# A change to a kernel

A Trainium2 kernel in raw Bass for eight cores. Each change is traced through the code before it is run; then its result is given, and at the end why.

## The inputs

From the reference program:

~~~python
kernel_name = 'mk_prb_d1_jaxref_2048_f175f1'
def setup_inputs(seed: int = 0):
    np.random.seed(seed)
    _w = jnp.asarray
    def _L0_attn_setup():
        import jax, jax.numpy as jnp
        import numpy as np
        D_MODEL = 2048
        D_INNER = 4096
        LN_EPS = 1e-05
        key = jax.random.key(seed)
        k1, k2, k3, k4 = jax.random.split(key, 4)
        B, S = (2, 4096)
        x = jax.random.normal(k1, (B, S, D_MODEL), dtype=jnp.float32)
        gamma = jnp.ones((D_MODEL,), dtype=jnp.float32)
        beta = jnp.zeros((D_MODEL,), dtype=jnp.float32)
        W_in = jax.random.normal(k2, (2 * D_INNER, D_MODEL), dtype=jnp.float32) * 0.02
        W_out = jax.random.normal(k3, (D_MODEL, D_INNER), dtype=jnp.float32) * 0.02
        dt_min, dt_max = (0.001, 0.1)
        dt = jax.random.uniform(k4, (D_INNER,), dtype=jnp.float32) * (dt_max - dt_min) + dt_min
        return {'x': x, 'gamma': gamma, 'beta': beta, 'W_in': W_in, 'W_out': W_out, 'dt': dt}
    _L0_attn_in = _L0_attn_setup()
    def _L0_ffn_setup():
        import jax, jax.numpy as jnp
        import numpy as np
        ZERO_POINT = 128.0
        def _dequant(wq, scale):
            return (wq.astype(jnp.float32) - ZERO_POINT) * scale[:, None]
        key = jax.random.key(seed)
        ks = jax.random.split(key, 7)
        H, I = (2048, 8192)
        B, S = (2, 2048)
        hidden_state = jax.random.normal(ks[0], (B, S, H), dtype=jnp.float32)
        gate_w = jax.random.randint(ks[1], (I, H), 0, 256, dtype=jnp.int32)
        up_w = jax.random.randint(ks[2], (I, H), 0, 256, dtype=jnp.int32)
        down_w = jax.random.randint(ks[3], (H, I), 0, 256, dtype=jnp.int32)
        gate_scale = jax.random.uniform(ks[4], (I,), dtype=jnp.float32) * 0.02
        up_scale = jax.random.uniform(ks[5], (I,), dtype=jnp.float32) * 0.02
        down_scale = jax.random.uniform(ks[6], (H,), dtype=jnp.float32) * 0.02
        return {'hidden_state': hidden_state, 'gate_w': gate_w, 'gate_scale': gate_scale, 'up_w': up_w, 'up_scale': up_scale, 'down_w': down_w, 'down_scale': down_scale}
    _L0_ffn_in = _L0_ffn_setup()
    _d = {
        "L0_attn_x": _L0_attn_in["x"],
        "L0_attn_gamma": _L0_attn_in["gamma"],
        "L0_attn_beta": _L0_attn_in["beta"],
        "L0_attn_W_in": _L0_attn_in["W_in"],
        "L0_attn_W_out": _L0_attn_in["W_out"],
        "L0_attn_dt": _L0_attn_in["dt"],
        "L0_ffn_gate_w": _L0_ffn_in["gate_w"],
        "L0_ffn_gate_scale": _L0_ffn_in["gate_scale"],
        "L0_ffn_up_w": _L0_ffn_in["up_w"],
        "L0_ffn_up_scale": _L0_ffn_in["up_scale"],
        "L0_ffn_down_w": _L0_ffn_in["down_w"],
        "L0_ffn_down_scale": _L0_ffn_in["down_scale"],
    }
    _x0 = _d["L0_attn_x"]
    _d["L0_attn_x"] = jax.random.normal(jax.random.fold_in(jax.random.key(seed), 1), (16, 2048, 2048), dtype=_x0.dtype)
    del _x0
    return _d
~~~

## The kernel

This version passes the check below. Parts that the changes do not touch are left out, as marked.

~~~python
import numpy as np
from contextlib import ExitStack
import concourse.bass as bass
import concourse.mybir as mybir
import concourse.bass_utils as _bu
from concourse.bass_utils import run_bass_kernel_spmd
_orig_run_command = _bu.run_command
def _run_command_ldwopt(argv, **kwargs):
    argv = [a.replace("--enable-ldw-opt=false", "--enable-ldw-opt=true")
            if isinstance(a, str) else a for a in argv]
    return _orig_run_command(argv, **kwargs)
if _bu.run_command is not _run_command_ldwopt:
    _bu.run_command = _run_command_ldwopt
F32 = mybir.dt.float32
BF16 = mybir.dt.bfloat16
I32 = mybir.dt.int32
AF = mybir.ActivationFunctionType
ALU = mybir.AluOpType
AX = mybir.AxisListType
D = 2048
DI = 4096
II = 8192
TPC = 4096
TILE = 1024
NT = TPC // TILE
EPS = 1e-5
H = 512
BANK = {5: 0, 3: 0, 6: 0, 2: 1, 4: 1, 7: 1, 1: 2}
FIRST = (2, 5, 1)
ORDER = (2, 5, 1, 4, 3, 7, 6)
R_W = 7
R_RAW = 3
SEQ = []
# ... lines 34 to 45 left out
NG = len(SEQ)
GI = {g: i for i, g in enumerate(SEQ)}
PROD = []
# ... lines 49 to 59 left out
NM = len(PROD)
STEPS = []
# ... lines 62 to 69 left out
IDX = {pm: i + 1 for i, pm in enumerate(PROD)}
UNITS = [g for g in SEQ if g[0] in "zgpu" or g[2] % 2 == 0]
NU = len(UNITS)
ND = sum(g[0] == "d" for g in UNITS)
D_OF = {u: sum(g[0] == "d" for g in UNITS[:u]) for u in range(NU)}
def loaded(t, u):
    kind, _, hc = UNITS[u]
    return kind == "d" and (t > 1 or (t == 1 and hc < 4))
def stored(t, u):
    kind, _, hc = UNITS[u]
    return kind == "d" and ((t == 0 and hc < 4) or (t == 1 and hc >= 4))
def both_groups(u):
    gi = GI[UNITS[u]]
    return sorted([(gi, m) for m in ORDER] + [(gi + 1, m) for m in ORDER], key=IDX.get)
def slots_of(t):
    out = []
    for u, (kind, n, hc) in enumerate(UNITS):
        gi = GI[(kind, n, hc)]
        for j, m in enumerate(ORDER):
            if loaded(t, u):
                out.append((u, both_groups(u)[2 * j:2 * j + 2], j))
            elif kind in "bd":
                out.append((u, [(gi, m), (gi + 1, m)], j))
            else:
                out.append((u, [(gi, m)], j))
    return sorted(out, key=lambda x: IDX[x[1][0]])
SLOTS = [s + (t,) for t in range(NT) for s in slots_of(t)]
NSLOT = len(SLOTS) // NT
SLOT_OF = {(t,) + pm: (place, h) for _, pms, place, t in SLOTS for h, pm in enumerate(pms)}
FREE, S_BEFORE, V_UPTO, A_UPTO, S_UPTO = [], [], [], [], []
PIECE = {}
# ... lines 101 to 109 left out
    elif _pms[0][1] in (3, 4):
# ... lines 111 to 121 left out
FORMED = [(t, u) for t in range(NT) for u in range(NU) if not loaded(t, u)]
F_OF = {tu: f for f, tu in enumerate(FORMED)}
U_SLOTS = {}
for _n, _s in enumerate(SLOTS):
    U_SLOTS.setdefault((_s[3], _s[0]), []).append(_n)
U_FIRST = {tu: min(ns) for tu, ns in U_SLOTS.items()}
U_LAST = {tu: max(ns) for tu, ns in U_SLOTS.items()}
INT_UPTO = []
# ... lines 130 to 133 left out
def counts(kinds):
    out, n = [], 0
    for g in SEQ:
        n += g[0] in kinds
        out.append(n)
    return out
N_AC = counts("zgpu")
N_L = counts("bd")
N_D = counts("d")
N_ZP = counts("zp")
N_O = counts("gubd")
N_GU = counts("gu")
N_G = counts("g")
FIRST_LOAD = {}
for _n, _s in enumerate(SLOTS):
    if loaded(_s[3], _s[0]):
        FIRST_LOAD.setdefault(_s[3], _n)
def upto(table, G):
    t, gi = divmod(G, NG)
    return table[-1] * t + table[gi]
def kind_of(G):
    return SEQ[G % NG][0]
def mdone(G, m):
    t, gi = divmod(G, NG)
    return t * NM + IDX[(gi, m)]
def build():
    nc = bass.Bass("TRN2", target_bir_lowering=False)
    x_td = nc.dram_tensor("x_td", [TPC, D], F32, kind="ExternalInput")
    x_dt = nc.dram_tensor("x_dt", [D, TILE], F32, kind="ExternalInput")
    x_ln = nc.dram_tensor("x_ln", [NT - 1, 32, 128, 512], F32, kind="ExternalInput")
    w_a = nc.dram_tensor("w_a", [32, 128, 4096], F32, kind="ExternalInput")
    w_b = nc.dram_tensor("w_b", [16, 128, 4096], F32, kind="ExternalInput")
    w_c = nc.dram_tensor("w_c", [64, 128, 4096], I32, kind="ExternalInput")
    w_d = nc.dram_tensor("w_d", [32, 128, 4096], I32, kind="ExternalInput")
    gamma_pm = nc.dram_tensor("gamma_pm", [128, 16], F32, kind="ExternalInput")
    beta_pm = nc.dram_tensor("beta_pm", [128, 16], F32, kind="ExternalInput")
    sg_pm = nc.dram_tensor("sg_pm", [128, 64], F32, kind="ExternalInput")
    su_pm = nc.dram_tensor("su_pm", [128, 64], F32, kind="ExternalInput")
    sd_pm = nc.dram_tensor("sd_pm", [128, 16], F32, kind="ExternalInput")
    dt_pm = nc.dram_tensor("dt_pm", [128, 32], F32, kind="ExternalInput")
    out_dt = nc.dram_tensor("out_dt", [D, TPC], F32, kind="ExternalOutput")
    w_scr = nc.dram_tensor("w_scr", [ND, 128, 14, H], BF16)
    x_scr = nc.dram_tensor("x_scr", [NT, 2, 4, 128, 4096], BF16)
    base_scr = nc.dram_tensor("base_scr", [NT, 16, 128, TILE], F32)
    rows_scr = nc.dram_tensor("rows_scr", [NT, 4, 3, 2, 128], F32)
    st = ExitStack()
    with st:
        def sem(name):
            return st.enter_context(nc.semaphore(name))
        def sems(name, n):
            return [sem(f"{name}{j}") for j in range(n)]
        def sb(name, shape, dt_):
            return st.enter_context(nc.sbuf_tensor(name, shape, dt_))
# ... lines 187 to 198 left out
        a_rows = sem("a_rows")
        a_rs = sem("a_rs")
        v_mu = sem("v_mu")
        p_mu = sem("p_mu")
# ... lines 203 to 205 left out
        a_aff = sem("a_aff")
        g_stg = sem("g_stg")
        g_base = sem("g_base")
        s_st = sem("s_st")
        v_bst = sem("v_bst")
# ... lines 211 to 234 left out
        g_u = sem("g_u")
        v_v = sem("v_v")
        a_v = sem("a_v")
        a_y2 = sem("a_y2")
        a_x2 = sem("a_x2")
        v_y2 = sem("v_y2")
        v_x2 = sem("v_x2")
        v_y3 = sem("v_y3")
        v_x3 = sem("v_x3")
        g_a = sem("g_a")
        a_sg = sem("a_sg")
        v_clip = sem("v_clip")
# ... lines 247 to 255 left out
        X = sb("X", [128, 7 * 4096], BF16)
        acc = sb("acc", [128, 16 * TILE], F32)
        hop = sb("hop", [128, 4 * 7 * H], BF16)
        W = sb("W", [128, R_W * 1024], BF16)
        raw = sb("raw", [128, R_RAW * 4096], BF16)
        T = sb("T", [128, 4 * H], F32)
        sgb = sb("sgb", [128, 4 * H], BF16)
        LN = sb("LN", [128, 2304], F32)
        psx = st.enter_context(nc.psum_tensor("psx", [128, H], F32))
        ps = [st.enter_context(nc.psum_tensor(f"ps{s}", [128, 3 * H], F32)) for s in range(2)]
        ln_row = LN[:, 0:768]
        ln_x = LN[:, 768:1280]
        ln_n = LN[:, 1280:1792]
        ln_o = [LN[:, 1792:2048].bitcast(BF16), LN[:, 2048:2304].bitcast(BF16)]
        st_buf = LN[:, 768:1792]
        bst = LN[:, 1792:1984]
        mv = LN[:, 1984:2000]
        st3 = LN[:, 2000:2024]
        ve = LN[:, 2024:2032]
        nt_ = LN[:, 2032:2040]
        def xt_chunk(c):
            src = X[:, c * 4096:(c + 1) * 4096] if c < 7 else hop[:, 0:4096]
            return src.bitcast(F32)
        x2t = [hop[:, 0:4096].bitcast(F32), hop[:, 4096:8192].bitcast(F32)]
        rs_row = hop[:, 10240:14336].bitcast(F32)
        stage = [LN[:, 512:768].bitcast(BF16), LN[:, 2048:2304].bitcast(BF16)]
        mup = LN[0:96, 0:512].bitcast(BF16)
        mu96 = sgb[:, 1024:1792]
        frac = LN[:, 2040:2041].bitcast(BF16)[:, 0:1]
        ident = sgb[:, 512:640]
        ones = sgb[:, 640:768]
        sp3 = [sgb[:, 768 + 32 * i:768 + 32 * i + 24] for i in range(3)]
        rem = sgb[:, 864:912].bitcast(F32)
        dsp = [sgb[:, 912 + 2 * i:914 + 2 * i] for i in range(3)]
        row_t = LN[0:24, 2048:2176]
        ident_n = LN[:, 0:64].bitcast(BF16)
        ones_n = LN[:, 64:128].bitcast(BF16)
        sp3_n = [LN[:, 128 + 16 * i:144 + 16 * i].bitcast(BF16)[:, 0:24] for i in range(3)]
        rem_n = LN[:, 176:200]
        def srow(r, h):
            j = 2 * r + h
            return ps[j // 3][:, (j % 3) * H:(j % 3 + 1) * H]
        def half(buf, h):
            return buf.rearrange("p (k n) -> p k n", k=2)[:, :, h * H:(h + 1) * H]
        def piece0(i):
            return i // 4, i // 2 % 2, i % 2
        def both(row):
            return row.unsqueeze(1).broadcast_to([128, 2, H])
        XB = (2, 6, 7, 5)
        def xsum(m, c):
            return 4 * (1, 4, 3, 7, 6).index(m) + c + 1
        def xop(m, kt, n=1):
            return X[:, (m - 1) * 4096 + kt * H:(m - 1) * 4096 + (kt + n) * H]
        def hopm(q, m):
            o = (q * 7 + m - 1) * H
            return hop[:, o:o + H]
        def bank(G, m):
            b = BANK[m]
            return ps[G % 2][:, b * H:(b + 1) * H]
        def tmp(G, j):
            o = ((G % 2) * 2 + j) * H
            return T[:, o:o + H]
        def accq(hc, r, c):
            o = (hc + 8 * r) * TILE + c * H
            return acc[:, o:o + H]
        def blk4(j):
            return sgb[:, j * H:(j + 1) * H]
        def wslot(N):
            place = SLOTS[N][2]
            return W[:, place * 1024:(place + 1) * 1024]
        def rawb(f, b):
            o = (f % R_RAW) * 4096 + b * 1024
            return raw[:, o:o + 1024]
        def pair_of(G):
            return upto(N_GU, G) - (kind_of(G) in "gu")
        def pe(e):
            e.wait_ge(g_id, 2)
# ... lines 333 to 339 left out
            for r in range(3):
                for c in range(8):
                    for i in range(3):
                        mm = e.matmul(srow(r, c // 4)[:, (c % 4) * 128:(c % 4 + 1) * 128],
                                      sp3[i][:, r * 8 + c:r * 8 + c + 1].broadcast_to([128, 128]), ident,
                                      start=(i == 0), stop=(i == 2), skip_group_check=True)
# ... lines 346 to 355 left out
            def turn_rows(t):
                e.wait_ge(g_id, 2 * t + 4)
                e.wait_ge(v_sp, t + 2)
                for i in range(3):
                    mm = e.matmul(psx[0:24, 0:128], sp3_n[i], ident_n, start=(i == 0), stop=(i == 2),
                                  skip_group_check=True)
                mm.then_inc(p_rows, 1)
            for t in range(NT):
                for gi, m, k0, k1 in STEPS:
                    kind, n, hc = SEQ[gi]
                    G = NG * t + gi
                    nk = 8 if kind in "zgpu" else 4
                    if kind == "z" and n == 15 and m == 2 and t + 1 < NT:
                        turn_rows(t)
# ... lines 370 to 396 left out
                    elif m == 1 and G >= 2:
                        e.wait_ge(v_v, G - 1)
                    elif m == 4:
                        e.wait_ge(a_s2, G + 1)
                    elif m == 3 and kind in "zgpu":
                        e.wait_ge(v_u, upto(N_AC, G))
                    elif m == 3:
                        e.wait_ge(a_s5, upto(N_L, G))
                    elif m == 7 and kind in "zp":
                        e.wait_ge(a_y2, upto(N_ZP, G))
                    elif m == 7:
                        e.wait_ge(v_y2, upto(N_O, G))
                    elif m == 6 and kind in "zp":
                        e.wait_ge(a_x2, upto(N_ZP, G))
                    elif m == 6:
                        e.wait_ge(v_x2, upto(N_O, G))
                    w0 = ring * 1024 + part * H
                    if t == 0 and kind == "b" and n == 0 and m in (4, 3):
# ... lines 415 to 418 left out
                    for kt in range(k0, k1):
                        mov = xop(m, kt) if kind in "zgpu" else hopm(kt, m)
                        mm = e.matmul(bank(G, m), W[:, w0 + kt * 128:w0 + (kt + 1) * 128], mov,
                                      start=(kt == 0 and m in FIRST), stop=(kt == nk - 1),
# ... lines 423 to 425 left out
        def sp(e):
# ... lines 427 to 430 left out
            for kp in range(8):
                for k in (kp, kp + 8):
                    e.dma_start(acc[:, k * TILE:(k + 1) * TILE],
                                x_dt[k * 128:(k + 1) * 128, :]).then_inc(s_xd[kp], 16)
            def store_rows(t):
                e.wait_ge(a_rows, t)
                for r in range(3):
                    e.dma_start(rows_scr[t][:, r].rearrange("s h n -> h s n"),
                                row_t[r * 8:(r + 1) * 8, :]).then_inc(s_rows, 16)
            def store_piece(i):
                kp, k2, h = piece0(i)
                e.wait_ge(g_stg, i + 1)
                e.dma_start(x_scr[0, 1][2 * k2 + h][:, kp * H:(kp + 1) * H], stage[i % 2]).then_inc(s_stg[i % 2], 16)
            for i in range(16):
                store_piece(i)
            def store_slot(N):
                u, pms, place, _ = SLOTS[N]
                e.wait_ge(v_fill, V_UPTO[N])
                e.wait_ge(a_fill, A_UPTO[N])
                i, j = (both_groups(u).index(pm) for pm in pms)
                e.dma_start(w_scr[D_OF[u]][:, i:j + 1:j - i],
                            wslot(N).rearrange("p (h n) -> p h n", h=2)).then_inc(s_wst[place], 16)
            def load_slot(N):
                u, pms, place, _ = SLOTS[N]
                e.wait_ge(p_m, FREE[N])
                if S_BEFORE[N]:
                    e.wait_ge(s_wst[place], 16 * S_BEFORE[N])
                i = both_groups(u).index(pms[0])
                e.dma_start(wslot(N).rearrange("p (h n) -> p h n", h=2),
                            w_scr[D_OF[u]][:, i:i + 2]).then_inc(s_wl[place], 16)
            X_AT = {(1, 2): 0, (1, 1): 1, (1, 3): 2, (2, 2): 3, (3, 2): 4, (3, 1): 5, (4, 2): 6, (4, 1): 7}
            def load_x(t, which, last, i):
                j = (0, 3, 2, 1)[i // 2]
                m, k = XB[j], i % 2
                e.wait_ge(p_m, mdone(last, m))
                e.dma_start(xop(m, 4 * k, 4), x_scr[t, which][j][:, k * 2048:(k + 1) * 2048]).then_inc(s_x[j], 16)
            def store_out(t, hc):
                e.wait_ge(g_a, 2 * upto(N_L, NG * t + GI[("d", 7, hc)]))
                for r in range(2):
                    k = hc + 8 * r
                    e.dma_start(out_dt[k * 128:(k + 1) * 128, t * TILE:(t + 1) * TILE],
                                acc[:, k * TILE:(k + 1) * TILE]).then_inc(s_ost[hc], 16)
            def load_base(t, hc):
                e.wait_ge(s_ost[hc], 32 * t)
                for r in range(2):
                    k = hc + 8 * r
                    e.dma_start(acc[:, k * TILE:(k + 1) * TILE], base_scr[t, k]).then_inc(s_base[hc], 16)
            def load_stat(t, i):
                if i:
                    e.wait_ge(v_bst, 32 * (t + 1) + 2 * i)
                r0 = (t + 1) * TILE + (i // 2) * 128
                e.dma_start(st_buf, x_td[r0:r0 + 128, (i % 2) * 1024:(i % 2 + 1) * 1024]).then_inc(s_st, 16)
            def load_ln(t, c):
                LU = 32 * t + c
                e.wait_ge(s_lb, 32 * LU)
                if c % 8 == 0:
                    e.wait_ge(g_n2, LU)
                    e.dma_start(ln_row, rows_scr[t + 1, c // 8].rearrange("r h n -> (r h n)")
                                .partition_broadcast(128)).then_inc(s_lnx, 16)
                e.dma_start(ln_x, x_ln[t, c]).then_inc(s_lnx, 16)
            def store_ln(t, c, which):
                sbk, kp = divmod(c, 8)
                e.wait_ge(a_lo[which], 32 * t + c + 1)
                o = kp * H + sbk * 128
                e.dma_start(x_scr[t + 1, which][:, :, o:o + 128].rearrange("j p n -> p j n"),
                            ln_o[which].rearrange("p (j n) -> p j n", j=4)).then_inc(s_lo[which], 16)
            def store_base(t, c):
                sbk, kp = divmod(c, 8)
                e.wait_ge(g_lb, 32 * t + c + 1)
                dst = base_scr[t + 1].rearrange("(k2 k) p (h s n) -> k p k2 h s n", k2=2, h=2, s=4)
                src = ln_x.rearrange("p (k h n) -> p k h n", k=2, h=2)
                for k2 in range(2):
                    e.dma_start(dst[kp, :, k2, :, sbk, :], src[:, k2]).then_inc(s_lb, 16)
            def gi_of(kind, n):
                return 2 * n + (kind == "g")
            nxt_st = nxt_ld = 0
            for t in range(NT):
                more = t + 1 < NT
                for i, (gi, m) in enumerate(PROD):
                    kind, n, hc = SEQ[gi]
                    while nxt_ld < len(SLOTS) and FREE[nxt_ld] <= NM * t + i:
                        u, _, _, tl = SLOTS[nxt_ld]
                        if loaded(tl, u):
                            if nxt_ld == FIRST_LOAD[tl]:
                                for r in range(R_W):
                                    e.wait_ge(s_wst[r], 16 * max(S_UPTO[x] for x in range(tl * NSLOT)
                                                                 if SLOTS[x][2] == r))
                            load_slot(nxt_ld)
                        nxt_ld += 1
                    while nxt_st < len(SLOTS) and FREE[nxt_st] + 3 <= NM * t + i:
                        u, _, _, tl = SLOTS[nxt_st]
                        if stored(tl, u):
                            store_slot(nxt_st)
                        nxt_st += 1
                    if t == 0 and i < 16:
                        store_piece(16 + i)
                    if kind == "b" and n == 3 and (hc, m) in X_AT:
                        if t == 0 and (hc, m) == (1, 2):
                            for j in range(2):
                                e.wait_ge(s_stg[j], 16 * 16)
                        load_x(t, 1, NG * t + GI[("g", 15, 0)], X_AT[hc, m])
                    elif kind == "d" and n == 7 and more and (hc, m) in X_AT:
                        if (hc, m) == (1, 2):
                            e.wait_ge(s_lo[0], 16 * 32 * (t + 1))
                            e.wait_ge(s_lo[1], 16 * 32 * (t + 1))
                            e.wait_ge(s_lb, 32 * 32 * (t + 1))
                        load_x(t + 1, 0, NG * t + GI[("u", 31, 0)], X_AT[hc, m])
                    if m == 2:
# ... lines 539 to 547 left out
                        if kind == "d" and n == 7:
                            if not more and hc >= 2:
                                store_out(t, hc - 2)
                            elif more and hc >= 4:
# ... lines 552 to 570 left out
        def pool(e):
            def load_raw(f):
                t, u = FORMED[f]
                kind, n, hc = UNITS[u]
                if f >= R_RAW:
                    tp, up = FORMED[f - R_RAW]
                    e.wait_ge(v_fill, V_UPTO[U_LAST[tp, up]])
                    e.wait_ge(a_fill, A_UPTO[U_LAST[tp, up]])
                if kind in "zg":
                    src = w_a[2 * n + (kind == "g")]
                elif kind in "pu":
                    src = w_c[2 * n + (kind == "u")]
                elif kind == "b":
                    src = w_b[4 * n + hc // 2]
                else:
                    src = w_d[4 * n + hc // 2]
                r = f % R_RAW
                e.dma_start(raw[:, r * 4096:(r + 1) * 4096], src).then_inc(s_raw[r], 16)
            def identity(n, to, ones):
                e.memset(ones, 1.0).then_inc(g_id, 1)
                e.wait_ge(g_id, 2 * n + 1)
                e.affine_select(to, ones, [[-1, 128]], ALU.is_equal, 0.0, base=0,
                                channel_multiplier=1).then_inc(g_id, 1)
# ... lines 594 to 598 left out
            def ln_part1(t, c):
                LU = 32 * t + c
# ... lines 601 to 607 left out
                e.wait_ge(g_sub, LU + 1)
                e.tensor_tensor(n2, n2, rs.unsqueeze(1).broadcast_to([128, 2, 256]), ALU.mult).then_inc(g_n1, 1)
                e.wait_ge(g_n1, LU + 1)
                e.tensor_tensor(ln_x, ln_x, ln_n, ALU.add).then_inc(g_lb, 1)
            def ln_part2(t, c):
                LU = 32 * t + c
                n2 = ln_n.rearrange("p (k n) -> p k n", k=2)
                e.wait_ge(a_lo[1], LU + 1)
                e.tensor_tensor(n2, n2, ln_row[:, 512:768].unsqueeze(1).broadcast_to([128, 2, 256]),
                                ALU.mult).then_inc(g_n2, 1)
            def start_piece(i):
                kp, k2, h = piece0(i)
                x = acc[:, (kp + 8 * k2) * TILE + h * H:(kp + 8 * k2) * TILE + (h + 1) * H]
                e.wait_ge(a_rs, 4)
                e.wait_ge(v_sub, 2 * kp + h + 1)
                if i >= 2:
                    e.wait_ge(s_stg[i % 2], 16 * (i // 2))
                e.tensor_tensor(stage[i % 2], x, rs_row[:, h * H:(h + 1) * H], ALU.mult).then_inc(g_stg, 1)
                e.wait_ge(v_xr, 2 * kp + h + 1)
                e.wait_ge(g_stg, i + 1)
                e.tensor_tensor(x, x, rs_row[:, TILE + h * H:TILE + (h + 1) * H], ALU.mult).then_inc(g_base, 1)
            for i in range(16):
                start_piece(i)
            nxt = R_RAW
            for t in range(NT):
                more = t + 1 < NT
                for i, (gi, m) in enumerate(PROD):
                    kind, n, hc = SEQ[gi]
                    G = NG * t + gi
                    while nxt < len(FORMED):
                        tp, up = FORMED[nxt - R_RAW]
                        if FREE[U_LAST[tp, up]] + 2 > NM * t + i:
                            break
                        if (kind, n) in (("b", 3), ("d", 7)) and hc < 3 and UNITS[FORMED[nxt][1]][0] in "zgpu":
                            break
                        load_raw(nxt)
                        nxt += 1
                    if t == 0 and i < 16:
                        start_piece(16 + i)
                    if m == 3 and kind == "z" and n == 12 and more:
                        if t == 0:
                            e.wait_ge(p_m, mdone(GI[("b", 0, 7)], 3))
                        identity(t + 1, ident_n, ones_n)
                    elif m == 2 and kind == "p" and more and n:
                        ln_part1(t, n)
                    elif m == 2 and kind == "u" and more and n == 0:
                        ln_part1(t, 0)
                        ln_part2(t, 0)
                    elif m == 2 and kind == "u" and more:
                        ln_part2(t, n)
                    elif m == 5 and kind in "bd":
                        e.wait_ge(a_s5, upto(N_L, G))
                        e.tensor_tensor(tmp(G, 0), tmp(G, 0), tmp(G, 1), ALU.add).then_inc(g_u, 1)
                    elif m in (7, 6) and kind in "bd":
                        if kind == "b":
                            e.wait_ge(v_v, G + 1)
                            v0 = v1 = tmp(G, 1)
                        else:
                            e.wait_ge(a_v, 2 * upto(N_D, G))
                            v0, v1 = tmp(G, 0), tmp(G, 1)
                        if m == 7:
                            e.wait_ge(v_y3, G + 1)
                            a, v = accq(hc, 0, 0), v0
                        else:
                            e.wait_ge(v_x3, G + 1)
                            a, v = accq(hc, 1, 1), v1
                        e.tensor_tensor(a, a, v, ALU.add).then_inc(g_a, 1)
        def act(e):
            e.dma_start(dtw[:, :], dt_pm[:, :]).then_inc(s_dtl, 16)
            for c in range(1, 8, 2):
                e.dma_start(xt_chunk(c), x_td[c * 128:(c + 1) * 128, :]).then_inc(s_xt[c], 16)
            e.wait_ge(v_dt, 2)
            e.activation(dtw[:, :], dtw[:, :], AF.Exp, bias=dts[:, 2:3], scale=-1.0).then_inc(a_dt, 1)
            def root(n):
                e.wait_ge(v_var, n + 1)
                t3 = st3[:, 8:16] if n % 2 == 0 else st3[:, 16:24]
                e.activation(t3, ve[:, :], AF.Sqrt).then_inc(a_sqrt, 1)
            root(0)
            root(1)
            e.wait_ge(s_cst, 80)
            e.wait_ge(p_rows, 1)
            for one in range(2):
                for h in range(2):
                    o = one * TILE + h * H
                    e.activation(rs_row[:, o:o + H], srow(1, h), AF.Copy, bias=float(one)).then_inc(a_rs, 1)
            for kp in range(8):
                for h in range(2):
                    e.wait_ge(v_xr, 2 * kp + h + 1)
                    for k2 in range(2):
                        k = kp + 8 * k2
                        o = k2 * TILE + h * H
                        e.activation(xop(XB[2 * k2 + h], kp), x2t[kp % 2][:, o:o + H], AF.Identity,
                                     bias=bet[:, k:k + 1], scale=gam[:, k:k + 1]).then_inc(a_aff, 1)
                if kp in (1, 3):
                    h = kp // 2
                    e.wait_ge(p_mu, h + 1)
                    e.activation(mup[:, h * H:(h + 1) * H], psx[0:96, :], AF.Copy).then_inc(a_mu, 1)
            def ln_cast(t, c):
                LU = 32 * t + c
                e.wait_ge(g_n1, LU + 1)
                if LU:
                    e.wait_ge(s_lo[1], 16 * LU)
                e.activation(ln_o[1], ln_n, AF.Copy).then_inc(a_lo[1], 1)
            def ln_affine(t, c):
                LU = 32 * t + c
                e.wait_ge(g_n2, LU + 1)
                if LU:
                    e.wait_ge(s_lo[0], 16 * LU)
                for k2 in range(2):
                    k = c % 8 + 8 * k2
                    ins = e.activation(ln_o[0][:, k2 * 256:(k2 + 1) * 256], ln_n[:, k2 * 256:(k2 + 1) * 256],
                                       AF.Identity, bias=bet[:, k:k + 1], scale=gam[:, k:k + 1])
                ins.then_inc(a_lo[0], 1)
            nf = 0
            nc_ = 0
            def a_fills(upto_m):
                nonlocal nf
                while nf < len(SLOTS) and FREE[nf] <= upto_m:
                    u, pms, _, t = SLOTS[nf]
                    if not loaded(t, u) and pms[0][1] in (3, 4):
                        piece(nf, t, u, pms[0][1])
                    nf += 1
            def piece(N, t, u, m):
                f = F_OF[(t, u)]
                e.wait_ge(s_raw[f % R_RAW], 16 * (f // R_RAW + 1))
                if FREE[N]:
                    e.wait_ge(p_m, FREE[N])
                if S_BEFORE[N]:
                    e.wait_ge(s_wst[SLOTS[N][2]], 16 * S_BEFORE[N])
                src = rawb(f, 0 if m == 3 else 3)
                dst = wslot(N)
                if UNITS[u][0] in "zgb":
                    e.activation(dst, src, AF.Copy).then_inc(a_fill, 1)
                else:
                    e.wait_ge(a_conv, 2 * INT_UPTO[f])
                    e.activation(dst, src, AF.Copy, bias=-128.0 if m == 3 else 128.0).then_inc(a_fill, 1)
            def conv(upto_m):
                nonlocal nc_
                while nc_ < len(FORMED):
                    t, u = FORMED[nc_]
                    if FREE[U_FIRST[t, u]] - 1 > upto_m:
                        break
                    if UNITS[u][0] in "pud":
                        e.wait_ge(s_raw[nc_ % R_RAW], 16 * (nc_ // R_RAW + 1))
                        for b in (3, 1):
                            e.activation(rawb(nc_, b), rawb(nc_, b), AF.Copy, bias=-256.0).then_inc(a_conv, 1)
                    nc_ += 1
            for t in range(NT):
                for i, (gi, m) in enumerate(PROD):
                    kind, n, hc = SEQ[gi]
                    G = NG * t + gi
                    P = pair_of(G) if kind in "zgpu" else 0
                    s0 = 1.0 if kind == "z" else sgc[:, n:n + 1]
                    s1 = 1.0 if kind == "z" else sgc[:, n + 32:n + 33]
                    sd0, sd1 = sdc[:, hc:hc + 1], sdc[:, hc + 8:hc + 9]
                    if m == 2:
                        if G >= 2 and kind_of(G - 2) in "gu":
                            e.wait_ge(v_h, 7 * upto(N_GU, G - 2))
                        elif G >= 2 and kind_of(G - 2) in "bd":
                            e.wait_ge(g_a, 2 * upto(N_L, G - 2))
                        elif G >= 2:
                            e.wait_ge(a_sg, 2 * upto(N_ZP, G - 2))
                        e.wait_ge(p_m, mdone(G, 2))
                        e.activation(tmp(G, 0), bank(G, 2), AF.Copy).then_inc(a_s2, 1)
                    elif m == 5 and kind in "bd":
                        e.wait_ge(p_m, mdone(G, 5))
                        e.activation(tmp(G, 1), bank(G, 5), AF.Copy).then_inc(a_s5, 1)
                    elif m == 7 and kind == "d":
                        e.wait_ge(v_v, G + 1)
                        e.activation(tmp(G, 0), tmp(G, 1), AF.Copy, scale=sd0).then_inc(a_v, 1)
                        e.wait_ge(a_v, 2 * upto(N_D, G) - 1)
                        e.activation(tmp(G, 1), tmp(G, 1), AF.Copy, scale=sd1).then_inc(a_v, 1)
                    elif m == 4 and kind in "zp":
                        e.wait_ge(v_h, 7 * P)
                        e.wait_ge(p_m, mdone(G, 4))
                        e.activation(blk4(1), bank(G, 4), AF.Silu, scale=s1).then_inc(a_y2, 1)
                    elif m == 3 and kind in "zp":
                        e.wait_ge(p_m, mdone(G, 3))
# ... lines 786 to 792 left out
                    elif kind == "g" and m in (4, 3, 7, 6):
                        if m == 4:
                            e.wait_ge(v_y2, upto(N_O, G))
                            buf = hopm(n % 4, 7)
                        elif m == 3:
                            e.wait_ge(v_x2, upto(N_O, G))
                            buf = hopm(n % 4, 6)
                        elif m == 7:
                            e.wait_ge(v_clip, 2 * upto(N_G, G) - 1)
                            buf = tmp(G, 1)
                        else:
                            e.wait_ge(v_clip, 2 * upto(N_G, G))
                            buf = tmp(G, 0)
                        e.activation(buf, buf, AF.Silu).then_inc(a_sc, 1)
                    if kind == "g" and m == 3 and n in (12, 13) and t + 1 < NT:
                        root(2 * (t + 1) + n - 12)
                    elif kind == "z" and m == 1 and n == 15 and t + 1 < NT:
                        e.wait_ge(p_rows, t + 2)
                        e.activation(row_t, psx[0:24, 0:128], AF.Copy).then_inc(a_rows, 1)
                    elif kind == "p" and m == 3 and n and t + 1 < NT:
                        ln_cast(t, n)
                    elif kind == "u" and m == 3 and t + 1 < NT:
                        if n == 0:
                            ln_cast(t, 0)
                        ln_affine(t, n)
                    conv(NM * t + i)
                    a_fills(NM * t + i)
        def dve(e):
            def newton(rsb, veb):
                e.reciprocal(rsb, rsb)
                e.drain()
                e.tensor_mul(nt_[:, :], rsb, rsb)
                e.drain()
                e.tensor_mul(nt_[:, :], nt_[:, :], veb)
                e.drain()
                e.tensor_scalar(nt_[:, :], nt_[:, :], -0.5, 1.5, ALU.mult, ALU.add)
                e.drain()
                e.tensor_mul(rsb, rsb, nt_[:, :])
                e.drain()
# ... lines 832 to 834 left out
            def stats1(n):
                e.wait_ge(v_bst, 32 * (n + 1))
                for c in range(8):
                    e.bn_aggr(mv[:, 2 * c:2 * c + 2], bst[:, c * 24:(c + 1) * 24])
                e.drain()
                e.tensor_scalar(ve[:, :], var, EPS, None, ALU.add).then_inc(v_var, 1)
            def stats2(n):
                e.wait_ge(a_sqrt, 2 * n + 1)
                newton(rs_, ve[:, :])
                e.tensor_mul(ve[:, :], rs_, rs_)
                e.drain()
                e.tensor_mul(ve[:, :], ve[:, :], var)
                e.drain()
                e.tensor_scalar(ve[:, :], ve[:, :], EPS, None, ALU.add).then_inc(v_var, 1)
            def stats3(n):
                e.wait_ge(a_sqrt, 2 * n + 2)
                newton(r2_, ve[:, :])
                e.tensor_copy(mu_, mean)
            def split(parts, left, src):
                e.drain()
                e.tensor_copy(parts[0], src)
                e.drain()
                e.tensor_tensor(left, src, parts[0], ALU.subtract)
                e.drain()
                e.tensor_copy(parts[1], left)
                e.drain()
                e.tensor_tensor(left, left, parts[1], ALU.subtract)
                e.drain()
                return e.tensor_copy(parts[2], left)
# ... lines 864 to 875 left out
            e.drain()
            e.tensor_scalar(dtw[:, :], dtw[:, :], dts[:, 3:4], None, ALU.mult)
            for c in range(8):
                e.wait_ge(s_xt[c], 16)
# ... lines 880 to 892 left out
            nfill = 0
            def fills(upto_m):
                nonlocal nfill
                while nfill < len(SLOTS) and FREE[nfill] <= upto_m:
                    u, pms, _, t = SLOTS[nfill]
                    if not loaded(t, u) and pms[0][1] not in (3, 4):
                        piece(nfill, t, u, pms[0][1])
                    nfill += 1
            def piece(N, t, u, m):
# ... lines 902 to 906 left out
                if FREE[N]:
                    e.wait_ge(p_m, FREE[N])
                if S_BEFORE[N]:
                    e.wait_ge(s_wst[SLOTS[N][2]], 16 * S_BEFORE[N])
# ... lines 911 to 923 left out
            for kp in range(8):
                e.wait_ge(s_xd[kp], 32)
                xk = acc.rearrange("p (k2 k n) -> p k2 k n", k2=2, k=8)[:, :, kp, :]
                for h in range(2):
                    xh = xk[:, :, h * H:(h + 1) * H]
                    e.tensor_tensor(xh, xh, both(srow(0, h)), ALU.subtract).then_inc(v_sub, 1)
                if kp >= 2:
                    e.wait_ge(a_aff, 4 * (kp - 1))
                for h in range(2):
                    e.wait_ge(v_sub, 2 * kp + h + 1)
                    e.tensor_tensor(half(x2t[kp % 2], h), xk[:, :, h * H:(h + 1) * H], both(srow(2, h)),
                                    ALU.mult).then_inc(v_xr, 1)
            def x_sum(s, j):
                m, c = (1, 4, 3, 7, 6)[j // 4], j % 4
                def x(op):
                    return xop(op, 2 * c, 2)
# ... lines 940 to 963 left out
            def take(kind, col, a, p):
                if kind == "b":
                    return e.tensor_tensor(a, p, a, ALU.add)
                return e.scalar_tensor_tensor(a, p, sdc[:, col:col + 1], a, ALU.mult, ALU.add)
            def stat(t, i):
                c, hf = divmod(i, 2)
                e.wait_ge(s_st, 16 * (16 * t + i + 1))
                for j in range(2):
                    o = (c * 4 + 2 * hf + j) * 6
                    e.bn_stats(bst[:, o:o + 6], st_buf[:, j * 512:(j + 1) * 512]).then_inc(v_bst, 1)
            for t in range(NT):
                more = t + 1 < NT
                for i, (gi, m) in enumerate(PROD):
                    kind, n, hc = SEQ[gi]
                    G = NG * t + gi
                    if kind in "zgpu":
                        fills(NM * t + i - 1)
                    elif m in (2, 5, 7, 1):
                        fills(NM * t + i)
                    A, B = tmp(G, 0), tmp(G, 1)
                    if kind in "bd":
                        a11, a12, a21, a22 = (accq(hc, r, c) for r in range(2) for c in range(2))
                        L = upto(N_L, G)
                        if kind == "b" and n == 0 and m == 2:
                            if t:
                                e.wait_ge(s_base[hc], 32 * t)
                            else:
                                e.wait_ge(g_base, 4 * (hc + 1))
                        if m == 4:
                            e.wait_ge(p_m, mdone(G, 4))
                            take(kind, hc + 8, a21, bank(G, 4)).then_inc(v_y2, 1)
                        elif m == 3:
# ... lines 996 to 998 left out
                            e.wait_ge(p_m, mdone(G, 1))
                            e.tensor_tensor(B, bank(G, 1), A, ALU.subtract).then_inc(v_v, 1)
                        elif m == 7:
                            if L > 8:
                                e.wait_ge(g_a, 2 * (L - 8) - 1)
                            e.wait_ge(p_m, mdone(G, 7))
                            take(kind, hc, a11, bank(G, 7)).then_inc(v_y3, 1)
                        elif m == 6:
                            if L > 8:
                                e.wait_ge(g_a, 2 * (L - 8))
                            e.wait_ge(p_m, mdone(G, 6))
                            take(kind, hc + 8, a22, bank(G, 6)).then_inc(v_x3, 1)
                        if hc >= 3 and m in (2, 5) and (kind == "b" and n == 3 or
                                                        kind == "d" and n == 7 and more):
                            x_sum(2 * t + (1 if kind == "b" else 2), 2 * (hc - 3) + (m == 5))
                        continue
                    P = pair_of(G)
                    q = n % 4
                    c0 = 4 * (upto(N_G, G) - 1)
                    h0 = 7 * P
                    z12, z21, z22, z11 = (blk4(j) for j in range(4))
# ... lines 1020 to 1024 left out
                        w0 = dtw[:, n:n + 1] if kind == "g" else suc[:, n:n + 1]
                        w1 = dtw[:, n + 16:n + 17] if kind == "g" else suc[:, n + 32:n + 33]
                    if m == 5:
                        e.wait_ge(a_s2, G + 1)
                        e.wait_ge(p_m, mdone(G, 5))
                        e.tensor_tensor(A, bank(G, 5), A, ALU.add).then_inc(v_u, 1)
                    elif m == 1:
                        e.wait_ge(v_u, upto(N_AC, G))
                        e.wait_ge(p_m, mdone(G, 1))
                        e.tensor_tensor(A, bank(G, 1), A, ALU.subtract).then_inc(v_v, 1)
                    elif m == 4:
                        if kind == "g":
                            if t == 0 and n == 2:
                                e.wait_ge(g_base, 32)
                            e.wait_ge(p_m, mdone(G, 4))
                            e.tensor_scalar(h21, bank(G, 4), 15.0, -15.0, ALU.min, ALU.max).then_inc(v_y2, 1)
                        elif kind == "u":
                            e.wait_ge(a_y2, P + 1)
                            e.wait_ge(p_m, mdone(G, 4))
                            e.scalar_tensor_tensor(h21, bank(G, 4), w1, z21, ALU.mult, ALU.mult).then_inc(v_y2, 1)
                    elif m == 3:
                        if kind == "g":
                            e.wait_ge(p_m, mdone(G, 3))
                            e.tensor_scalar(h12, bank(G, 3), 15.0, -15.0, ALU.min, ALU.max).then_inc(v_x2, 1)
                        elif kind == "u":
                            e.wait_ge(a_x2, P + 1)
                            e.wait_ge(p_m, mdone(G, 3))
                            e.scalar_tensor_tensor(h12, bank(G, 3), w0, z12, ALU.mult, ALU.mult).then_inc(v_x2, 1)
                    elif m == 7:
                        e.wait_ge(v_v, G + 1)
                        e.wait_ge(p_m, mdone(G, 7))
                        e.tensor_tensor(B, bank(G, 7), A, ALU.add).then_inc(v_y3, 1)
                        if kind == "g":
# ... lines 1058 to 1060 left out
                            e.wait_ge(a_y2, P + 1)
                            e.scalar_tensor_tensor(h21, h21, w1, z21, ALU.mult, ALU.mult)
                            e.wait_ge(a_x2, P + 1)
                            e.scalar_tensor_tensor(h12, h12, w0, z12, ALU.mult, ALU.mult)
                            e.wait_ge(a_sc, c0 + 3)
                            e.wait_ge(a_sg, 2 * P + 1)
                            e.scalar_tensor_tensor(h11, B, w0, z11, ALU.mult, ALU.mult).then_inc(v_h, 1)
                        elif kind == "u":
                            e.wait_ge(v_y3, G + 1)
                            e.wait_ge(a_sg, 2 * P + 1)
                            e.scalar_tensor_tensor(h11, B, w0, z11, ALU.mult, ALU.mult).then_inc(v_h, 1)
                    elif m == 6:
                        e.wait_ge(p_m, mdone(G, 6))
                        e.tensor_tensor(A, bank(G, 6), A, ALU.add).then_inc(v_x3, 1)
                        if kind == "g":
# ... lines 1076 to 1078 left out
                            e.wait_ge(a_sg, 2 * P + 2)
                            e.scalar_tensor_tensor(h22, A, w1, z22, ALU.mult, ALU.mult).then_inc(v_h, 1)
                        elif kind == "u":
                            e.wait_ge(v_x3, G + 1)
                            e.wait_ge(a_sg, 2 * P + 2)
                            e.scalar_tensor_tensor(h22, A, w1, z22, ALU.mult, ALU.mult).then_inc(v_h, 1)
                        if kind in "gu":
                            e.wait_ge(v_h, h0 + 2)
# ... lines 1087 to 1113 left out
_CACHE = {}
def _pairs(w, m_half, k_half, kts):
    rows, cols = w.shape
    a = w.reshape(2, m_half // 128, 128, 2, k_half // (128 * kts), kts, 128)
    return np.ascontiguousarray(a.transpose(1, 4, 6, 0, 3, 5, 2))
# ... lines 1119 to 1131 left out
    def two_rows(a):
        hc, ne = a.shape[:2]
        a = a.reshape(hc // 2, 2, ne, 128, 4, 512).transpose(2, 0, 3, 4, 1, 5)
        return np.ascontiguousarray(a).reshape(ne * hc // 2, 128, 4096)
    def cols(v):
        return np.ascontiguousarray(np.asarray(v, f32).reshape(-1, 128).T)
# ... lines 1138 to 1160 left out
def kernel(**inputs):
    in_maps = _prep(inputs)
    if "nc" not in _CACHE:
        _CACHE["nc"] = build()
    res = run_bass_kernel_spmd(_CACHE["nc"], in_maps, core_ids=list(range(8)))
    parts = []
    for c in range(8):
        o = np.asarray(res.results[c]["out_dt"], np.float32)
        parts.append(np.ascontiguousarray(o.T).reshape(2, 2048, 2048))
    return np.concatenate(parts, axis=0)
~~~

## The check

Each version is built for the chip and then run in the instruction-level simulator with its race detector on. The run must end, and the outputs must be finite and agree with the reference within bounds. A version can fail by a data race, a semaphore race, a deadlock, NaN or inf, wrong values, a read of memory that it has not written, or a refusal by the build. The simulator fills memory that was never written with NaN and refuses most reads of bytes that still belong to an earlier tile.

## Change 1, to the kernel above

~~~diff
--- before.py
+++ after.py
@@ -277,7 +277,7 @@
             src = X[:, c * 4096:(c + 1) * 4096] if c < 7 else hop[:, 0:4096]
             return src.bitcast(F32)
         x2t = [hop[:, 0:4096].bitcast(F32), hop[:, 4096:8192].bitcast(F32)]
-        rs_row = hop[:, 10240:14336].bitcast(F32)
+        rs_row = [hop[:, 12288:14336].bitcast(F32), LN[:, 768:1792]]
         stage = [LN[:, 512:768].bitcast(BF16), LN[:, 2048:2304].bitcast(BF16)]
         mup = LN[0:96, 0:512].bitcast(BF16)
         mu96 = sgb[:, 1024:1792]
@@ -478,6 +478,8 @@
             def load_stat(t, i):
                 if i:
                     e.wait_ge(v_bst, 32 * (t + 1) + 2 * i)
+                elif t == 0:
+                    e.wait_ge(g_base, 32)
                 r0 = (t + 1) * TILE + (i // 2) * 128
                 e.dma_start(st_buf, x_td[r0:r0 + 128, (i % 2) * 1024:(i % 2 + 1) * 1024]).then_inc(s_st, 16)
             def load_ln(t, c):
@@ -522,8 +524,8 @@
                         if stored(tl, u):
                             store_slot(nxt_st)
                         nxt_st += 1
-                    if t == 0 and i < 16:
-                        store_piece(16 + i)
+                    if t == 0 and i < 32 and i % 2:
+                        store_piece(16 + i // 2)
                     if kind == "b" and n == 3 and (hc, m) in X_AT:
                         if t == 0 and (hc, m) == (1, 2):
                             for j in range(2):
@@ -622,10 +624,10 @@
                 e.wait_ge(v_sub, 2 * kp + h + 1)
                 if i >= 2:
                     e.wait_ge(s_stg[i % 2], 16 * (i // 2))
-                e.tensor_tensor(stage[i % 2], x, rs_row[:, h * H:(h + 1) * H], ALU.mult).then_inc(g_stg, 1)
+                e.tensor_tensor(stage[i % 2], x, rs_row[0][:, h * H:(h + 1) * H], ALU.mult).then_inc(g_stg, 1)
                 e.wait_ge(v_xr, 2 * kp + h + 1)
                 e.wait_ge(g_stg, i + 1)
-                e.tensor_tensor(x, x, rs_row[:, TILE + h * H:TILE + (h + 1) * H], ALU.mult).then_inc(g_base, 1)
+                e.tensor_tensor(x, x, rs_row[1][:, h * H:(h + 1) * H], ALU.mult).then_inc(g_base, 1)
             for i in range(16):
                 start_piece(i)
             nxt = R_RAW
@@ -642,8 +644,8 @@
                             break
                         load_raw(nxt)
                         nxt += 1
-                    if t == 0 and i < 16:
-                        start_piece(16 + i)
+                    if t == 0 and i < 32 and i % 2 == 0:
+                        start_piece(16 + i // 2)
                     if m == 3 and kind == "z" and n == 12 and more:
                         if t == 0:
                             e.wait_ge(p_m, mdone(GI[("b", 0, 7)], 3))
@@ -663,7 +665,7 @@
                             e.wait_ge(v_v, G + 1)
                             v0 = v1 = tmp(G, 1)
                         else:
-                            e.wait_ge(a_v, 2 * upto(N_D, G))
+                            e.wait_ge(a_v, 2 * upto(N_D, G) - (m == 7))
                             v0, v1 = tmp(G, 0), tmp(G, 1)
                         if m == 7:
                             e.wait_ge(v_y3, G + 1)
@@ -688,8 +690,7 @@
             e.wait_ge(p_rows, 1)
             for one in range(2):
                 for h in range(2):
-                    o = one * TILE + h * H
-                    e.activation(rs_row[:, o:o + H], srow(1, h), AF.Copy, bias=float(one)).then_inc(a_rs, 1)
+                    e.activation(rs_row[one][:, h * H:(h + 1) * H], srow(1, h), AF.Copy, bias=float(one)).then_inc(a_rs, 1)
             for kp in range(8):
                 for h in range(2):
                     e.wait_ge(v_xr, 2 * kp + h + 1)
@@ -745,7 +746,7 @@
                 nonlocal nc_
                 while nc_ < len(FORMED):
                     t, u = FORMED[nc_]
-                    if FREE[U_FIRST[t, u]] - 1 > upto_m:
+                    if FREE[U_FIRST[t, u]] - 6 > upto_m:
                         break
                     if UNITS[u][0] in "pud":
                         e.wait_ge(s_raw[nc_ % R_RAW], 16 * (nc_ // R_RAW + 1))
@@ -763,13 +764,19 @@
                     if m == 2:
                         if G >= 2 and kind_of(G - 2) in "gu":
                             e.wait_ge(v_h, 7 * upto(N_GU, G - 2))
-                        elif G >= 2 and kind_of(G - 2) in "bd":
+                        elif G >= 2 and kind_of(G - 2) in "bd" and kind in "zgpu":
                             e.wait_ge(g_a, 2 * upto(N_L, G - 2))
+                        elif G >= 2 and kind_of(G - 2) == "d":
+                            e.wait_ge(g_a, 2 * upto(N_L, G - 2) - 1)
+                        elif G >= 2 and kind_of(G - 2) == "b":
+                            e.wait_ge(v_v, G - 1)
                         elif G >= 2:
                             e.wait_ge(a_sg, 2 * upto(N_ZP, G - 2))
                         e.wait_ge(p_m, mdone(G, 2))
                         e.activation(tmp(G, 0), bank(G, 2), AF.Copy).then_inc(a_s2, 1)
                     elif m == 5 and kind in "bd":
+                        if G >= 2 and kind_of(G - 2) in "bd":
+                            e.wait_ge(g_a, 2 * upto(N_L, G - 2))
                         e.wait_ge(p_m, mdone(G, 5))
                         e.activation(tmp(G, 1), bank(G, 5), AF.Copy).then_inc(a_s5, 1)
                     elif m == 7 and kind == "d":
@@ -816,7 +823,8 @@
                             ln_cast(t, 0)
                         ln_affine(t, n)
                     conv(NM * t + i)
-                    a_fills(NM * t + i)
+                    if kind in "zgpu" or m not in (2, 5):
+                        a_fills(NM * t + i)
         def dve(e):
             def newton(rsb, veb):
                 e.reciprocal(rsb, rsb)
@@ -1034,7 +1042,7 @@
                         e.tensor_tensor(A, bank(G, 1), A, ALU.subtract).then_inc(v_v, 1)
                     elif m == 4:
                         if kind == "g":
-                            if t == 0 and n == 2:
+                            if t == 0 and n == 3:
                                 e.wait_ge(g_base, 32)
                             e.wait_ge(p_m, mdone(G, 4))
                             e.tensor_scalar(h21, bank(G, 4), 15.0, -15.0, ALU.min, ALU.max).then_inc(v_y2, 1)
~~~

### Trace

1. The hunks, in order.
- `rs_row` becomes a list: half 0 is `hop[:, 12288:14336]`, half 1 is `LN[:, 768:1792]`.
- `load_stat(0, 0)` gains `wait_ge(g_base, 32)`.
- SP stores piece `16 + i // 2` at odd i below 32.
- `start_piece` indexes `rs_row[0]` and `rs_row[1]`, and pieces 16 to 31 run at even i below 32.
- Pool's `a_v` wait drops by one when m is 7.
- ACT writes `rs_row[one]`.
- `conv` looks 6 positions ahead instead of 1.
- ACT's m == 2 wait is split by kind, and m == 5 gains a `g_a` wait.
- `a_fills` is skipped in b/d groups at m 2 and 5.
- DVE's `g_base` wait moves from g n == 2 to n == 3.

2. Shape and space of `rs_row`. 2048 bf16 columns are 1024 fp32, and `LN[:, 768:1792]` is 1024 fp32. `h * H:(h + 1) * H` reaches 1024, so both fit. No tensor grows. ACT reads `srow(1, h)` in PSUM and writes SBUF, and Pool reads SBUF only. Both are legal.

3. Is half 0 overwritten while Pool still reads it? `hopm(q, m)` starts at `(q * 7 + m - 1) * 512`. Column 12288 is index 24, which is q = 3, m = 4. Group q = 2 covers indices 14 to 20 and ends at 10752, below 12288. The first writes into the region therefore belong to n = 3. In the g group, ORDER puts m = 4 ahead of m 3, 7 and 6, and DVE there waits `g_base` 32 before writing h21. ACT's Silu on `hopm(n % 4, 7)` waits `v_y2`, which follows. The x2t buffers end at column 8192. Moving the wait from n = 2 to n = 3 matches the smaller region.

4. Is half 1 shared with anything live? `LN[:, 768:1792]` is ln_x, ln_n and st_buf. The stage buffers are 512:768 and 2048:2304, mup ends at 512 and bst starts at 1792, so none overlap. ACT writes it and signals `a_rs`; `start_piece` waits `a_rs` 4. The first printed overwriter is `load_stat(0, 0)`, which now waits for all 32 `g_base` increments. Later stat loads and `load_ln` follow on the same SP stream, and `load_stat` with i > 0 waits `v_bst`, which needs the first load. `load_ln` belongs to the p/u phase, where `ln_part1` runs. The overwrite is ordered.

5. Can that new wait block SP against itself? `g_base` 32 needs `start_piece(31)`, which waits `s_stg[1]` at 16 * 15 = 240, so piece 29 must be stored. SP stores piece 16 + 13 = 29 at i = 27. The wait is safe only if `load_stat(0, 0)` is issued after position 27. Its call sits in left-out lines. The printed constraints leave room: `identity` at z n = 12 waits for b n = 0 work, so SEQ has b n = 0 before z n = 12; `root(2)` at g n = 12 needs the sixteen stat loads first. `gi_of` suggests an offset. A call in the first four groups would deadlock, and the printed lines do not show one.

6. Stage ring at the new pace. Pool at i = 0 starts piece 16 and needs piece 14 stored, which is in SP's initial sixteen. At i = 2k Pool starts 16 + k and needs piece 14 + k, stored at SP i = 2(k - 2) + 1 = 2k - 3. Last trip: piece 31 at i = 30 needs piece 29 from i = 27. SP's i = 31 stores piece 31. No cycle exists here. Reuse of the stage bytes by ln_row, row_t or ident_n comes later, and `load_x(0, 1)` still waits 256 on both stage semaphores.

7. Could DVE's wait at g n = 3 (around position 50) block Pool before position 30? Pool's `load_raw` there waits only for fills whose FREE + 2 is at most 30, which DVE does by position 29. ACT likewise. This closes.

8. `a_v` at m = 7. ACT's first activation writes tmp(G, 0), giving count 2N - 1; the second rewrites tmp(G, 1). Pool at m = 7 reads tmp(G, 0) alone, so 2N - 1 suffices; m = 6 still waits 2N. One engine increments the semaphore in order.

9. ACT m == 2 overwriting tmp(G, 0). If G - 2 is d, the last reader is Pool's m = 7 add, whose `g_a` is 2N_L - 1 (DVE's existing `2 * (L - 8) - 1` uses the same numbering). If G - 2 is b, Pool's adds read only tmp 1; tmp 0 is last read by DVE's subtract in its m == 3 branch, which makes `v_v` G - 1. With G = 10, count 9 means groups 0 to 8 are done. Both are exact. For z/g/p/u groups the full count stays, and there DVE writes B only after `a_s2`.

10. Does tmp(G, 1) lose its guard? In b/d groups ACT's m = 5 is its first writer, and it now waits `g_a` 2N_L(G - 2) itself. Pool's m = 6 read of G - 2 is covered. Where G - 2 is g, u, z or p, the m == 2 branch still waits `v_h` or `a_sg` in full. DVE's later write of B follows the Pool sum; its wait is in left-out lines that this change does not touch.

11. Did anything lean on `a_s2` to imply the old `g_a`? PE's m = 4 waits `a_s2` for the PSUM bank read, and PSUM reuse has its own waits on `v_v`, `v_y2` and `v_x2`. The accumulator blocks a11 and a22 have their own `g_a` waits with L - 8. Nothing printed depended on the stronger wait.

12. `conv` six ahead: can ACT wait for a raw load that itself needs an ACT fill not yet issued? Raw f needs the fills of f - 3. For z/g/p/u, U_LAST of f - 3 is freed at least 11 positions before U_FIRST of f. Less 6 leaves 5, while Pool loads at +2. For p0 after b n = 3, the load is put off to hc 3 and conv comes near hc 6. No cycle. The in-place conversion follows `s_raw`, and fills wait `a_conv`.

13. Skipping `a_fills` at m 2 and 5 delays a fill by at most two positions. ACT-filled places hold m 3 and 4, normally freed at those steps and reused about seven positions later. With five positions of room from step 12, PE and Pool still progress.

14. Every suspicion that the printed lines decide closes. The riskiest new access is `rs_row[1]` under st_buf, closed by `e.wait_ge(g_base, 32)` in `load_stat`; the remaining exposure is the unseen position of that call. The forecast is a pass.

Verdict before the run: it passes the check (chance of passing: 80 in 100).

### Result

The version passed the check. It also gave the right result on a Trainium2 chip.

## Why change 1 passed

A near version failed with a data race:

~~~text
RaceCondition: Single-core race (core 0)
WRITE(T) without proper synchronization with prior op READ(T) which is Pool instruction #109, but this WRITE is only synchronized with Pool instructions through #107.
Prior Instruction I-84533 :  PL TensorTensor out=[dt.float32@acc_set+14848:[[16384, 128], [1, 512]]] in=[dt.float32@acc_set+14848:[[16384, 128], [1, 512]], dt.float32@T_set+1536:[[2048, 128], [1, 512]]] op=AluOpType.add  update:S[g_a]++1
Current Instruction I-44430 : DVE TensorTensor out=[dt.float32@T_set+1536:[[2048, 128], [1, 512]]] in=[dt.float32@ps1_set+512:[[1536, 128], [1, 512]], dt.float32@T_set+1024:[[2048, 128], [1, 512]]] op=AluOpType.add  update:S[v_y3]++1
~~~

From that version to this one:

~~~diff
--- before.py
+++ after.py
@@ -765,4 +765,6 @@
                         if G >= 2 and kind_of(G - 2) in "gu":
                             e.wait_ge(v_h, 7 * upto(N_GU, G - 2))
+                        elif G >= 2 and kind_of(G - 2) in "bd" and kind in "zgpu":
+                            e.wait_ge(g_a, 2 * upto(N_L, G - 2))
                         elif G >= 2 and kind_of(G - 2) == "d":
                             e.wait_ge(g_a, 2 * upto(N_L, G - 2) - 1)
~~~

The weakest place is the new split of ACT's m == 2 wait. The early release is sound only where the first writer of `tmp(G, 1)` in group G, which reuses the block of G - 2, has its own guard. In b and d groups it does: ACT's m == 5 branch now waits `g_a` at `2 * upto(N_L, G - 2)`. In z, g, p and u groups DVE writes that block at m == 7, `e.tensor_tensor(B, bank(G, 7), A, ALU.add)`, with no `g_a` wait there. Its protection is transitive: DVE's m == 5 waits `a_s2` G + 1, and ACT issues that copy only after the full `g_a` count, kept by `in "bd" and kind in "zgpu"`.

The near version lacked that branch. Its message shows the pair: Pool's read of T+1536 while adding into acc+14848, which is `accq(6, 1, 1)` at m == 6, against DVE's `v_y3` write of T+1536, `tmp` of an odd group. The write was ordered only through Pool #107, not #109. Likely the earlier group was of kind b, since `v_v` alone covers neither Pool add, while the d count would cover the m == 7 add.

The deciding rule, from the message and the code, is that a write on one engine needs a semaphore chain to the last read on another. On the chip this version gave the right result; the near version there: not run.

The trace in hindsight. The forecast was right. Step 9 decided it: "For z/g/p/u groups the full count stays, and there DVE writes B only after `a_s2`", and that full count is exactly what the near version lost. Step 10 closed the b and d side with the new m == 5 wait. One clause is false: step 6 names `ident_n` among the tiles that reuse the stage bytes, but `ident_n` is in `LN[:, 0:64]`, under `mup`, while the stage buffers are columns 512:768 and 2048:2304; the verdict does not rest on it. Step 5 rested on the left-out call of `load_stat` and on a guessed SEQ order; steps 12 and 13 rested on left-out tables for their 11, five and seven positions. The pass settles those doubts for this program: no deadlock arose from the new `g_base` wait, the earlier `conv` or the delayed `a_fills`. Step 14 ranked `rs_row[1]` as riskiest, while the near version's run broke at the `tmp` guard of step 9.

To carry over. When a wait on one engine is loosened for a double-buffered scratch block, list every later writer of each half by group kind, including writers on other engines that were ordered only through that engine's next increment.
